# Two per-sample generated convolutions, each with a feed-forward block and residual

A Trainium2 kernel in raw Bass, and a series of changes to it. Each change is traced through the code, then its result is given.

The kernel runs two layers, one `nc.Block()` after the other, over `TURNS` = 8 turns of `TB` = 16 samples each. In a turn the tensor engine sums `SUBS` = 4 convolution groups into `bank[0]` to `bank[3]`, and the scalar and vector engines split each sum into a high and a low part for a feed-forward block: `Silu` gate and up products in layer 0, permuted `Gelu` heads in layer 1. `add_residual` then reads the output banks and adds them onto the tiles that hold the input rows, and the sync queue stores those tiles. Meanwhile `step` and `keep` build the next turn's convolution taps in six steps, and the last turn of layer 0 also prepares turn 0 of layer 1. Each engine has its own program, so within a block only the counts of semaphores such as `S.conv_ready`, `S.z_ready`, `S.kept`, `S.seed` and `S.out_ready` order the engines on shared banks and tiles.

## The inputs

The reference program's inputs, by name, type and shape:

~~~text
x: float32 [128, 32, 512]
cond_512: float32 [128, 64]
L0_cond_weights: float32 [4, 32, 32, 3]
L0_cond_biases: float32 [4, 32]
L0_cond_mod_w: float32 [4, 32, 64]
L0_cond_mod_b: float32 [4, 32]
L0_ffn_w_gate_up: float32 [2752, 512]
L0_ffn_w_down: float32 [512, 1376]
L1_cond_weights: float32 [4, 32, 32, 3]
L1_cond_biases: float32 [4, 32]
L1_cond_mod_w: float32 [4, 32, 64]
L1_cond_mod_b: float32 [4, 32]
L1_ffn_up: float32 [16, 32, 128]
L1_ffn_down: float32 [16, 128, 32]
L1_ffn_perm: int32 [512]
~~~

## The kernel

This version passes the check below. Parts that the changes do not touch are left out, as marked.

~~~python
from contextlib import ExitStack
import numpy as np
import concourse.bass as bass
from concourse import mybir
F32 = mybir.dt.float32
F32R = mybir.dt.float32r
I32 = mybir.dt.int32
ALU = mybir.AluOpType
ACT = mybir.ActivationFunctionType
BATCH, CH, LEN = 128, 32, 512
P = 128
J = 4
NBLK = LEN // J
STYLE = 64
KT = 3
LAYERS = 4
SCALE = float(1.0 / np.sqrt(CH * KT ** 2))
EPS = 1e-8
BLUR = [0.125, 0.375, 0.375, 0.125]
TB = 16
TOK = TB * CH
TURNS = BATCH // TB
GB = 4
GROUPS = BATCH // GB
SUBS = TB // GB
HB = TB // 2
HN = HB * CH
INNER = NBLK - 2
TQ, TL, TU = 5, 7, 9
WINDOWS = 3 * J
FF = 1376
FCH = [(c, min(P, FF - c)) for c in range(0, FF, P)]
NF = len(FCH)
HEADS, HM = 16, 128
HPQ = P // CH
SEG = 3
NX, N1, NY, NZ, NV, NVB = 12, 10, 17, 14, 12, 9
A0, A1, A2, A3, D3, D1, S2, S3 = range(8)
NTAB = 8
# ... lines 40 to 49 left out
class Sems:
    def __init__(self, ctx, nc, L):
        def sem(name):
            return ctx.enter_context(nc.semaphore(f"{name}_{L}"))
# ... lines 54 to 100 left out
E_DMAS = J * J
STEPS = 6
STEP_SQ, STEP_SUMS, STEP_TAB, STEP_A4 = 11, 12, 25, 26
STEP_LIFT = 36
STEP_STYLED = 47
# ... lines 106 to 126 left out
def build(nc, d, out):
    x1_dram = nc.dram_tensor("x1_scratch", [BATCH, CH, J, NBLK], F32, kind="Internal").ap()
    x_of = [d["x0"], x1_dram]
    y_of = [x1_dram, out]
    a4_dram = [nc.dram_tensor(f"a4_rows_{L}", [BATCH, CH], F32, kind="Internal").ap() for L in range(2)]
    edge_dram = [nc.dram_tensor(f"edge_rows_{L}", [2 * SEG, J, GROUPS, GB, CH], F32, kind="Internal").ap()
                 for L in range(2)]
    MM = nc.tensor.matmul
    V = nc.vector
    with ExitStack() as top:
        def sb(name, shape, dt=F32, c=top):
            return c.enter_context(nc.sbuf_tensor(name, shape, dt))
        bank = [top.enter_context(nc.psum_tensor(f"bank{i}", [P, 512], F32)) for i in range(8)]
        sems = [Sems(top, nc, L) for L in range(2)]
        zeroed = top.enter_context(nc.semaphore("zeroed"))
        pick_in = top.enter_context(nc.semaphore("pick_in"))
        zeros_ready = top.enter_context(nc.semaphore("zeros_ready"))
        pick_ready = top.enter_context(nc.semaphore("pick_ready"))
# ... lines 145 to 181 left out
        def by_layer(v):
            return v.rearrange("p (l n) -> p l n", l=LAYERS)
# ... lines 184 to 199 left out
        def load_styles(sp, L):
            S = sems[L]
# ... lines 202 to 204 left out
        def load_lifts(sp, L):
            S = sems[L]
            for dst, src in ((w2r[:], d["w2r"][L]), (coef[:], d["coef"]), (w4[:], d["w4"][L]),
                             (bias[:], d["bias"][L]), (ident[:], d["ident"]), (lift1, d["lift1"][L]),
                             (lift3a[:], d["lift3a"][L]), (lift3b[:], d["lift3b"][L])):
                sp.dma_start(dst, src).then_inc(S.lift_in, 16)
        N_STYLE, N_LIFT = 4, 8
        def load_a4(q, L, t):
# ... lines 213 to 221 left out
        def style_products(pe, L, b):
            pe.wait_ge(sems[L].style_in, 16 * N_STYLE)
            for l in range(LAYERS):
                last = MM(b[:, l * BATCH:(l + 1) * BATCH], modw[:, l, :], cond, start=True, stop=True)
            last.then_inc(sems[L].prods, 1)
        def style_sums(pe, L, b):
            pe.wait_ge(sems[L].vec, STEP_SQ)
            for l in range(LAYERS):
                last = MM(b[:, l * BATCH:(l + 1) * BATCH], wsq[:, l, :, :].rearrange("p r o -> p (r o)"),
                          sq[:, l, :], start=True, stop=True)
            last.then_inc(sems[L].prods, 1)
# ... lines 233 to 239 left out
        def style_factors_1(dve, L, link, b):
            S = sems[L]
# ... lines 242 to 254 left out
        def style_factors_2(dve, L, link, b):
            S = sems[L]
# ... lines 257 to 270 left out
        def style_factors_3(dve, L, link, b):
            S = sems[L]
# ... lines 273 to 294 left out
        def step(pe, L, t, n, banks):
            S = sems[L]
            a, b = banks
            hh, st = divmod(n, 3)
            if n > 0:
                pe.wait_ge(S.kept, STEPS * t + n)
            if st == 0:
                pe.wait_ge(S.seed, 4 * t + 2 * (hh + 1))
                MM(a[:, 0:HN], lift1[:, 0:P], r0, start=True, stop=True)
                last = MM(a[0:CH, HN:2 * HN], lift1[:, P:P + CH], r0, start=True, stop=True)
            if st == 1:
                la, lb = (x.rearrange("p a b -> p (a b)") for x in (lift2a[:], lift2b))
                for c0, at in ((0, 0), (3 * CH, HN)):
                    MM(a[:, at:at + HN], la[:, c0:c0 + P], h1a[:], start=True, stop=False)
                    last = MM(a[:, at:at + HN], lb[:, c0:c0 + P], h1b, start=False, stop=True)
            if st == 2:
                MM(a[:, 0:HN], lift3b[:, 0:P], h2b[:], start=True, stop=True)
                MM(a[:, HN:2 * HN], lift3a[:, 0:P], h2a[:], start=True, stop=False)
                MM(a[:, HN:2 * HN], lift3b[:, P:2 * P], h2b[:], start=False, stop=True)
                last = MM(b[0:CH, 0:HN], lift3a[:, P:P + CH], h2a[:], start=True, stop=True)
            last.then_inc(S.lifted, 1)
        def first_matrix(dve, L, t, hh):
            S = sems[L]
            f = tab[0:KT * CH, A3, bass.ds(t * TB + hh * HB, HB)].unsqueeze(2).to_broadcast([KT * CH, HB, CH])
            w = w4[:].unsqueeze(1).to_broadcast([KT * CH, HB, CH])
            V.tensor_tensor(r0.rearrange("p (b o) -> p b o", b=HB), w, f, ALU.mult).then_inc(S.seed, 1)
            dve.wait_ge(S.a4_in, 16 * t + 16)
            dve.wait_ge(S.seed, 4 * t + 2 * hh + 1)
            V.tensor_tensor(r0, r0, a4[:, hh * HN:(hh + 1) * HN], ALU.mult).then_inc(S.seed, 1)
        def keep(dve, L, t, n, banks):
            S = sems[L]
            a, b = banks
            hh, st = divmod(n, 3)
            dve.wait_ge(S.lifted, STEPS * t + n + 1)
            if st == 2 and not (isinstance(t, int) and t == 0 and hh == 0):
                dve.wait_ge(S.e_in[1 - hh], 16 * E_DMAS * t + 16 * E_DMAS * hh)
            tiles = {0: ((h1a[:], a, 0, P), (h1b, a, HN, CH)),
                     1: ((h2a[:], a, 0, P), (h2b[:], a, HN, P)),
                     2: ((h3[:, 0, :], a, 0, P), (h3[:, 1, :], a, HN, P), (h3[0:CH, 2, :], b, 0, CH))}[st]
            for dst, src, at, m in tiles:
                f = tab[0:m, (A2, A1, A0)[st], bass.ds(t * TB + hh * HB, HB)].unsqueeze(2).to_broadcast([m, HB, CH])
                last = V.tensor_tensor(dst.rearrange("p (b o) -> p b o", b=HB),
                                       src[0:m, at:at + HN].rearrange("p (b o) -> p b o", b=HB), f, ALU.mult)
            last.then_inc(S.kept, 1)
            if n == 0:
                first_matrix(dve, L, t, 1)
        def net_tiles(steps, one, two, ta, bd, e, banks, net_in):
            G = steps.groups
# ... lines 343 to 351 left out
        def net_products(pe, L, T, stage):
            S = sems[L]
            bd, at = T["bd"], T["steps"]
            G = at.groups
            banks = T["banks"][stage]
            def taps(dst, l, ks, moving):
                for n, (k, src) in enumerate(zip(ks, moving)):
                    last = MM(dst, bd[:, l * KT + k, :], src, start=(n == 0), stop=(n == len(ks) - 1))
                last.then_inc(S.net, 1)
            def win(t, g0, gn, a, n):
                return T[t][:, g0:g0 + gn, :, a:a + n].rearrange("p g s n -> p (g s) n")
            def cols(b, gn, n):
                return b[:, 0:gn * SEG * n].rearrange("p (g n) -> p g n", n=n)
            if stage == 1:
                pe.wait_ge(S.net_in, T["net_in"])
                pe.wait_ge(S.vec, at.x)
                for c, (g0, gn) in enumerate(at.one_chunks):
                    taps(cols(banks[c], gn, N1), 0, range(KT), [win("nx", g0, gn, k, N1) for k in range(KT)])
            if stage == 2:
                pe.wait_ge(S.vec, at.one)
                for c, (g0, gn) in enumerate(at.one_chunks):
                    taps(cols(banks[2 * c], gn, 9), 1, (0, 2), [win("n1", g0, gn, 1, 9), win("n1", g0, gn, 0, 9)])
                    taps(cols(banks[2 * c + 1], gn, 8), 1, (1,), [win("n1", g0, gn, 1, 8)])
            if stage == 3:
                pe.wait_ge(S.vec, at.z)
                for c, (g0, gn) in enumerate(at.v_chunks):
                    taps(cols(banks[c], gn, NV), 2, range(KT), [win("nz", g0, gn, k, NV) for k in range(KT)])
            if stage == 4:
                pe.wait_ge(S.vec, at.vb)
                dst = banks[0][:, 0:SEG * G * J].rearrange("p (s g j) -> p g s j", s=SEG, j=J)
                taps(dst, 3, range(KT), [T["nvb"][:, :, :, k:k + 7:2] for k in range(KT)])
            if stage == 5:
                pe.wait_ge(S.vec, at.o)
                for s in range(SEG):
                    last = nc.tensor.transpose(banks[0][0:G * J, s * P:(s + 1) * P],
                                               T["ta"][:, s * G * J:(s + 1) * G * J], ident[:])
                last.then_inc(S.net, 1)
        def net_values(dve, L, T, link, stage):
            S = sems[L]
            at = T["steps"]
            G = at.groups
            own = slice(at.g0, at.g0 + G)
            banks = T["banks"].get(stage)
            def evacuate(b, dst, g0, gn, n, fa_, fb_):
                src = b[:, 0:gn * SEG * n].rearrange("p (g s n) -> p g s n", g=gn, s=SEG)
                g = slice(at.g0 + g0, at.g0 + g0 + gn)
# ... lines 398 to 400 left out
                link(V.tensor_tensor(dst, dst, y, ALU.add))
            def blur(dst, src, n, gain):
                w = [src[:, :, :, t:t + n].rearrange("p g s n -> p (g s) n") for t in range(4)]
                o = dst[:, :, :, 0:n].rearrange("p g s n -> p (g s) n")
# ... lines 405 to 463 left out
        def net_left(pe, L, T, stage):
            at = T["steps"]
            pe.wait_ge(sems[L].vec, (at.x, at.one, at.y, at.v, at.o, at.edge)[stage])
        def store_edges(sp, L, T, stored):
            at = T["steps"]
            sp.wait_ge(sems[L].vec, at.edge)
            G = at.groups
# ... lines 471 to 485 left out
        def load_res(sp, L, t, s, res):
            NR = res.shape[1]
            x_rows = x_of[L].rearrange("b c j n -> (b c) (j n)")
            sp.dma_start(res[:, s % NR, :], x_rows[bass.ds(t * TOK + s * P, P), :]).then_inc(sems[L].res_in[s % NR], 16)
        def store_out(sp, L, t, s, res):
            NR = res.shape[1]
            y_rows = y_of[L].rearrange("b c j n -> (b c) (j n)")
            sp.wait_ge(sems[L].out_ready, SUBS * t + s + 1 + OUT0)
            sp.dma_start(y_rows[bass.ds(t * TOK + s * P, P), :], res[:, s % NR, :]).then_inc(sems[L].out_done[s % NR], 16)
        def reload_res(sp, L, t, s, res):
            NR = res.shape[1]
            if L == 0:
                sp.wait_ge(sems[L].ends_kept, SUBS * t + s + 1)
            sp.wait_ge(sems[L].out_done[s % NR], 16 * (SUBS // NR * t + s // NR + 1))
            load_res(sp, L, *((t, s + NR) if s + NR < SUBS else (t + 1, s + NR - SUBS)), res)
        def sync_turn(sp, L, t, res, edges=None):
            S = sems[L]
            NR = res.shape[1]
            sp.wait_ge(S.conv_ready, SUBS * t + SUBS)
            load_x(sp, L, t + 1)
            load_rows(sp, L, t + 1)
            for hh in range(2):
                sp.wait_ge(S.kept, STEPS * t + STEPS + 3 * (hh + 1))
                spread(sp, L, hh)
            if edges is not None:
                store_edges(sp, L, edges, 2)
            for s in range(SUBS):
                store_out(sp, L, t, s, res)
                reload_res(sp, L, t, s, res)
        def conv_bank(g):
            return bank[(g + 2) % SUBS]
        def convolve(pe, L, t, zero_rows=None):
            S = sems[L]
            pe.wait_ge(S.x_in, 16 * J * t + 16 * J)
            if zero_rows is None:
                pe.wait_ge(S.rows_in, 16 * J * t + 16 * J)
            for g in range(SUBS):
                if g % 2 == 0:
                    pe.wait_ge(S.e_in[g // 2], 16 * E_DMAS * t + 16 * E_DMAS)
                if g == 2 and L == 1 and not (isinstance(t, int) and t == 0):
                    pe.wait_ge(S.out_ready, SUBS * t - SUBS + 2 + OUT0)
                MM(conv_bank(g)[:, :], pick[:], rows[:, g, :] if zero_rows is None else zero_rows,
                   start=True, stop=False)
                for bb in range(GB):
                    b = GB * g + bb
                    dst = conv_bank(g)[0:INNER, P * bb:P * (bb + 1)].rearrange("p (j o) -> p j o", j=J)
                    for s in (-1, 0, 1):
                        last = MM(dst, xin[:, b, 1 + s:1 + s + INNER],
                                  taps_e[:, J * (1 - s):J * (2 - s), CH * b:CH * (b + 1)],
                                  start=False, stop=(bb == GB - 1 and s == 1 and zero_rows is None))
                if zero_rows is None:
                    last.then_inc(S.conv_ready, 1)
            if zero_rows is not None:
                pe.wait_ge(S.rows_in, 16 * J * t + 16 * J)
                for g in range(SUBS):
                    MM(conv_bank(g)[:, :], pick[:], rows[:, g, :], start=False, stop=True).then_inc(S.conv_ready, 1)
        def three(dst, w_hi, w_lo, m_hi, m_lo, first, final):
            MM(dst, w_hi, m_hi, start=first, stop=False)
            MM(dst, w_hi, m_lo, start=False, stop=False)
            return MM(dst, w_lo, m_hi, start=False, stop=final)
        def z_view(z, g):
            return z[:, :, P * g:P * (g + 1)].rearrange("p j (b o) -> p b j o", b=GB)
        def z_bank(g):
            return conv_bank(g)[:, :].rearrange("p (b j o) -> p b j o", b=GB, j=J)
        def z_high_parts(act, L, t, z_hi):
            for g in range(SUBS):
                act.wait_ge(sems[L].conv_ready, SUBS * t + g + 1)
                nc.scalar.activation(z_view(z_hi, g), z_bank(g), ACT.Copy).then_inc(sems[L].z_high, 1)
        def z_low_parts(dve, L, t, z_hi, z_lo):
            for g in range(SUBS):
                dve.wait_ge(sems[L].z_high, SUBS * t + g + 1)
                V.tensor_tensor(z_view(z_lo, g), z_bank(g), z_view(z_hi, g).bitcast(F32),
                                ALU.subtract).then_inc(sems[L].z_ready, 1)
        def add_residual(dve, L, t, res, banks, end=None):
            S = sems[L]
            NR = res.shape[1]
            for s in range(SUBS):
                dve.wait_ge(S.acc_ready, SUBS * t + s + 1)
                if end is not None and s >= 2:
                    dve.wait_ge(S.res_end_in, 16)
                    V.tensor_tensor(end[:, s % 2, :], banks[s][:, :], end[:, s % 2, :], ALU.add).then_inc(S.out_ready, 1)
                    continue
                dve.wait_ge(S.res_in[s % NR], 16 * (SUBS // NR * t + s // NR + 1))
                V.tensor_tensor(res[:, s % NR, :], banks[s][:, :], res[:, s % NR, :], ALU.add).then_inc(S.out_ready, 1)
        with ExitStack() as ctx:
            S, N = sems
# ... lines 572 to 592 left out
            with ExitStack() as pre:
# ... lines 594 to 597 left out
                T = net_tiles(NetSteps(0, GROUPS, STEP_STYLED, 0), before_rows[:], two, ta, bd, e,
# ... lines 599 to 610 left out
            N_GU = len(pieces)
# ... lines 612 to 615 left out
            BRIDGE = {1: {1: ("style", 0)}, 2: {1: ("style", 1)}, 3: {1: ("style", 2)}, 4: {1: ("net", 1)},
# ... lines 617 to 619 left out
            NT = (GROUPS // 2) * SEG
# ... lines 621 to 628 left out
            with nc.Block() as block:
                @block.sync
                def _(sp):
                    load_styles(sp, 0)
                    sp.dma_start(pick_raw, d["pick"]).then_inc(pick_in, 16)
                    load_lifts(sp, 0)
                    sp.dma_start(xe1[:], d["xe0"]).then_inc(S.net_in, 16)
# ... lines 636 to 654 left out
                    t = TURNS - 1
                    sp.wait_ge(S.conv_ready, SUBS * TURNS)
                    load_styles(sp, 1)
                    load_lifts(sp, 1)
# ... lines 659 to 667 left out
                    spread(sp, 1, 0)
                    sp.wait_ge(S.second_ready, NF * TURNS)
                    x_rows = x_of[0].rearrange("b c j n -> (b c) (j n)")
                    sp.dma_start(res_end[:], x_rows[t * TOK + 2 * P:(t + 1) * TOK, :]
# ... lines 672 to 677 left out
                def _(pool):
# ... lines 679 to 685 left out
                    def keep_ends(t, s, tile):
                        pool.wait_ge(S.out_ready, SUBS * t + s + 1 + OUT0)
                        tile = tile[:, s % 2, :].rearrange("p (j n) -> p n j", j=J)
                        ends = xe1[:, bass.ds(t * SUBS + s, 1), :, :]
# ... lines 690 to 699 left out
                def _(pe):
                    def gate_up(t, c, between=None):
                        i0, m = FCH[c]
                        if c >= 2:
                            pe.wait_ge(S.mul_done, NF * t + c - 1)
                        for which, ready in ((0, S.first_ready), (1, S.second_ready)):
                            if which == 1 and between is not None:
# ... lines 707 to 713 left out
                    def down(t, c):
                        i0, m = FCH[c]
                        pe.wait_ge(S.hid_ready, NF * t + c + 1)
                        for s in range(SUBS):
                            hi = hid_hi[0:m, c % 2, P * s:P * (s + 1)]
# ... lines 719 to 725 left out
                    def bridge(t, c, place):
                        kind, n = BRIDGE.get(c, {}).get(place, (None, 0))
                        if kind is not None:
                            pe.wait_ge(S.mul_done, NF * t + c)
                        if kind == "style":
                            (style_products, style_sums, style_flip)[n](pe, 1, pair(c + 1)[0])
                        if kind == "net":
                            net_products(pe, 1, T1, n)
                        if kind == "step":
                            step(pe, 1, 0, n, bridge_banks(c, n))
                    def bridge_left(c):
                        for kind, n in BRIDGE.get(c, {}).values():
                            if kind == "style":
                                pe.wait_ge(N.vec, (STEP_SQ, STEP_SUMS, STEP_A4)[n])
                            if kind == "net":
                                net_left(pe, 1, T1, n)
                            if kind == "step":
                                pe.wait_ge(N.kept, n + 1)
                    def turn(t, more):
                        pe.wait_ge(S.out_ready, SUBS * t + OUT0)
                        if more:
                            step(pe, 0, t + 1, 0, (bank[4], bank[5]))
                        pe.wait_ge(S.z_ready, SUBS * t + SUBS)
                        for c in range(NF):
                            if more and 2 <= c <= STEPS:
                                pe.wait_ge(S.kept, STEPS * t + STEPS + c)
                            if not more:
                                bridge_left(c - 1)
                                gate_up(t, c, lambda: bridge(t, c, 0))
                            else:
                                gate_up(t, c)
                            other = pair(c + 1)
                            if c >= 1:
                                pe.wait_ge(S.mul_done, NF * t + c)
                            if more and 1 <= c < STEPS:
                                step(pe, 0, t + 1, c, other)
                            if not more:
                                bridge(t, c, 1)
                            if c == 1 and more:
                                pe.wait_ge(S.kept, STEPS * t + STEPS + 1)
                            if c >= 1:
                                down(t, c - 1)
                        down(t, NF - 1)
                        pe.wait_ge(S.mul_done, NF * t + NF)
                        if more:
                            convolve(pe, 0, t + 1)
                        else:
                            bridge_left(NF - 1)
                            convolve(pe, 1, 0)
                    style_products(pe, 0, bank[0])
                    style_sums(pe, 0, bank[1])
                    style_flip(pe, 0, bank[2])
                    first = (bank[4], bank[5])
                    step(pe, 0, 0, 0, first)
                    step(pe, 0, 0, 1, first)
                    net_products(pe, 0, T, 1)
                    step(pe, 0, 0, 2, first)
# ... lines 783 to 799 left out
                def _(act):
# ... lines 801 to 805 left out
                    act.wait_ge(pick_in, 16)
                    nc.scalar.activation(pick[:], pick_raw, ACT.Copy).then_inc(pick_ready, 1)
                    style_root(act, 0)
                    for i, (src, hi, lo) in enumerate(pieces):
# ... lines 810 to 815 left out
                    act.wait_ge(zeroed, 1)
                    nc.scalar.activation(zero_rows, taps_e[CH:CH + 2 * SEG, 0, :], ACT.Copy).then_inc(zeros_ready, 1)
                    def turn(t, more):
                        if more:
                            act.wait_ge(S.seed, 4 * t + 4)
                            load_a4(act, 0, t + 1)
                        z_high_parts(act, 0, t, z_hi)
                        for c in range(NF):
                            m = FCH[c][1]
                            act.wait_ge(S.first_ready, NF * t + c + 1)
                            if c >= 2:
                                act.wait_ge(S.hid_ready, NF * t + c - 1)
                            nc.scalar.activation(hid[0:m, c % 2, :], pair(c)[0][0:m, :], ACT.Silu).then_inc(S.act_done, 1)
                            if not more and c == 2:
                                style_root(act, 1)
                    with act.Fori(0, TURNS - 1) as t:
                        turn(t, True)
                    turn(TURNS - 1, False)
                    act.wait_ge(S.second_ready, NF * TURNS)
                    for dst, src in ((prow_i[:], d["perm_row"].partition_broadcast(P)), (pcol_i[:], d["perm_col"]),
                                     (posrow[:], d["pos_row"].partition_broadcast(P)), (poscol[:], d["pos_col"])):
                        act.dma_start(dst, src).then_inc(N.piece_in[1], 16)
                    act.dma_start(stage[:], d["up"]).then_inc(N.piece_in[0], 16)
                    act.dma_start(bd_1[:], d["bd"][1]).then_inc(N.net_in, 16)
                    act.dma_start(hd[:], d["hd"]).then_inc(N.piece_in[2], 16)
                @block.vector
                def _(dve):
# ... lines 843 to 846 left out
                    first = (bank[4], bank[5])
                    dve.engine_nop().then_inc(S.out_ready, OUT0)
                    first_matrix(dve, 0, 0, 0)
                    style_factors_4(dve, 0, link)
# ... lines 851 to 876 left out
                    def hidden(t, c, m):
                        k = c % 2
                        if c >= 2:
                            dve.wait_ge(S.down_done, (NF - 1) * t + c - 1)
                        V.tensor_copy(hid_hi[0:m, k, :], hid[0:m, k, :]).then_inc(S.high_done, 1)
                        dve.wait_ge(S.high_done, NF * t + c + 1)
                        V.tensor_tensor(hid_lo[0:m, k, :], hid[0:m, k, :], hid_hi[0:m, k, :].bitcast(F32),
                                        ALU.subtract).then_inc(S.hid_ready, 1)
                    def turn(t, more):
                        if more:
                            first_matrix(dve, 0, t + 1, 0)
                        z_low_parts(dve, 0, t, z_hi, z_lo)
                        if more:
                            keep(dve, 0, t + 1, 0, (bank[4], bank[5]))
                        for c in range(NF):
                            m = FCH[c][1]
                            if not more:
                                bridge(c, 0)
                            dve.wait_ge(S.act_done, NF * t + c + 1)
                            dve.wait_ge(S.second_ready, NF * t + c + 1)
                            V.tensor_tensor(hid[0:m, c % 2, :], hid[0:m, c % 2, :], pair(c)[1][0:m, :],
                                            ALU.mult).then_inc(S.mul_done, 1)
                            dve.wait_ge(S.mul_done, NF * t + c + 1)
                            hidden(t, c, m)
                            other = pair(c + 1)
                            if more and 1 <= c < STEPS:
                                keep(dve, 0, t + 1, c, other)
                            if not more:
                                bridge(c, 1)
                        add_residual(dve, 0, t, res, bank[4:8], None if more else res_end)
# ... lines 907 to 909 left out
        with ExitStack() as ctx:
            B, S = sems
            sb("second_tiles", [P, second_bytes // 4], F32, ctx)
            res = sb("res1", [P, SUBS, TOK], F32, ctx)
            wide = (GROUPS // 2) * SEG
            one, two, ta = (sb(f"net_{n}_1", [P, w], F32, ctx)[:] for n, w in
                            (("one", wide * NY), ("two", wide * NZ), ("ta", wide * NZ)))
            e = sb("net_e_1", [GROUPS // 2 * J, 2 * SEG * P], F32R, ctx)[:]
            z_hi = sb("z_hi_1", [P, J, TOK], F32R, ctx)
            z_lo = sb("z_lo_1", [P, J, TOK], F32R, ctx)
            NH = 2 * HPQ
            STEP_AT = {0: 1, 2: 2, 6: 3, 9: 4, 13: 5}
            hid = sb("hid1", [P, NH, TOK], F32, ctx)
            tp = sb("tp", [3 * CH, NH, TOK], F32R, ctx)
            warm = sb("warm", [P, 1], F32, ctx)
            y_hi = sb("y_hi", [P, J, TOK], F32R, ctx)
            y_lo = sb("y_lo", [P, J, TOK], F32R, ctx)
            cbanks = (bank[6], bank[7])
            T2 = net_tiles(NetSteps(GROUPS // 2, GROUPS // 2, T1["steps"].edge, T1["steps"].p_end),
                           one, two, ta, bd_1[:], e, {1: cbanks[1:2], 2: cbanks, 3: cbanks, 4: cbanks[1:2],
                                                 5: cbanks[0:1]}, 32)
            NET_AT = {1: 1, 5: 2, 9: 3, 13: 4, 15: 5}
            STEP_AT_FIRST = {2: 1, 3: 2, 7: 3, 11: 4, 14: 5}
            obanks = (bank[0], bank[1], bank[6], bank[7])
            with nc.Block() as block:
                @block.sync
                def _(sp):
                    for s in range(2):
                        sp.wait_ge(B.out_done[s], 16 * (2 * TURNS))
                    for s in range(SUBS):
                        load_res(sp, 1, 0, s, res)
                    sync_turn(sp, 1, 0, res, T2)
                    with sp.Fori(1, TURNS - 1) as t:
                        sync_turn(sp, 1, t, res)
                    for s in range(SUBS):
                        store_out(sp, 1, TURNS - 1, s, res)
                    for s in range(SUBS):
                        sp.wait_ge(S.out_done[s], 16 * TURNS)
                @block.gpsimd
                def _(pool):
                    G = nc.gpsimd
                    for i in range(4):
                        h = slice(4 * i, 4 * i + 4)
                        pool.wait_ge(S.piece_hi, i + 1)
                        low = slice(2 * CH, 3 * CH)
                        G.tensor_tensor(up[low, h, :], stage[low, h, :], up_part[low, h, :].bitcast(F32),
                                        ALU.subtract).then_inc(S.piece_lo, 1)
                    pool.wait_ge(S.piece_in[1], 16 * 4)
                    pool.wait_ge(S.piece_lo, 4)
                    G.tensor_copy(pcol[:], pcol_i[:]).then_inc(S.onehot, 1)
                    pool.wait_ge(S.onehot, 1)
                    for j in range(J):
                        G.tensor_scalar(scatter[:, j, :], posrow[:], pcol[:, j:j + 1], None, ALU.is_equal).then_inc(S.onehot, 1)
                @block.tensor
                def _(pe):
                    def permute(t, q):
                        if q >= 2:
                            pe.wait_ge(S.t_ready, HEADS * t + HPQ * (q - 1))
                        dst = bank[q % 2][:, :]
                        for j in range(J):
                            w = gather[:, j, P * q:P * (q + 1)]
                            MM(dst, w, z_hi[:, j, :], start=(j == 0), stop=False)
                            last = MM(dst, w, z_lo[:, j, :], start=False, stop=(j == J - 1))
                        last.then_inc(S.perm_ready, 1)
                    def head_up(t, h):
                        pe.wait_ge(S.t_ready, HEADS * t + h + 1)
                        if h >= 2:
                            pe.wait_ge(S.act_done, HEADS * t + h - 1)
                        MM(bank[2 + h % 2][:, :], up[:, h, :], tp[:, h % NH, :],
                           start=True, stop=True).then_inc(S.first_ready, 1)
                    def heads_down(t, q):
                        pe.wait_ge(S.act_done, HEADS * t + HPQ * (q + 1))
                        if q >= 2:
                            pe.wait_ge(S.y_ready, J * t + q - 1)
                        for r in range(HPQ):
                            h = HPQ * q + r
                            last = MM(bank[4 + q % 2][CH * r:CH * (r + 1), :], hd[:, h, :], hid[:, h % NH, :],
                                      start=True, stop=True)
                        last.then_inc(S.sum_ready, 1)
                    def turn(t, more, first=False):
                        pe.wait_ge(S.out_ready, SUBS * t + OUT0)
                        if more and not first:
                            step(pe, 1, t + 1, 0, cbanks)
                        pe.wait_ge(S.z_ready, SUBS * t + SUBS)
                        if first:
                            pe.wait_ge(S.gathers, 1 + J)
                        permute(t, 0)
                        permute(t, 1)
                        if first:
                            step(pe, 1, t + 1, 0, cbanks)
                        if first:
                            pe.wait_ge(S.up_high, 4)
                            pe.wait_ge(S.piece_lo, 4)
                            pe.wait_ge(S.piece_in[2], 16)
                        for h in range(HEADS):
                            head_up(t, h)
                            if h in (3, 7):
                                permute(t, 2 + h // 4)
                            steps = STEP_AT_FIRST if first else STEP_AT
                            if first and (h in NET_AT or h in steps):
                                pe.wait_ge(S.kept, STEPS + 1 + sum(a < h for a in steps))
                                net_left(pe, 1, T2, sum(a < h for a in NET_AT))
                            if more and h in steps:
                                step(pe, 1, t + 1, steps[h], cbanks)
                            if first and h in NET_AT:
                                net_products(pe, 1, T2, NET_AT[h])
                            if h in (5, 9, 13):
                                heads_down(t, (h - 5) // 4)
                        if more:
                            pe.wait_ge(S.kept, STEPS * t + 2 * STEPS)
                        if first:
                            net_left(pe, 1, T2, 5)
                            pe.wait_ge(S.onehot, 1 + J)
                        for qs in ((0, 1), (2,), (3,)):
                            for q in qs:
                                pe.wait_ge(S.y_ready, J * t + q + 1)
                            for s in range(SUBS):
                                for q in qs:
                                    MM(obanks[s][:, :], y_hi[:, q, P * s:P * (s + 1)], scatter[:, q, :],
                                       start=(q == 0), stop=False)
                                    last = MM(obanks[s][:, :], y_lo[:, q, P * s:P * (s + 1)], scatter[:, q, :],
                                              start=False, stop=(q == J - 1))
                                if q == J - 1:
                                    last.then_inc(S.acc_ready, 1)
                            if qs == (0, 1):
                                heads_down(t, J - 1)
                        if more:
                            convolve(pe, 1, t + 1)
                    turn(0, True, True)
                    with pe.Fori(1, TURNS - 1) as t:
                        turn(t, True)
                    turn(TURNS - 1, False)
                def split_high(act, t, h):
                    src = bank[h // HPQ % 2][CH * (h % HPQ):CH * (h % HPQ + 1), :]
                    if h % HPQ == 0:
                        act.wait_ge(S.perm_ready, J * t + h // HPQ + 1)
                    if h >= NH:
                        act.wait_ge(S.first_ready, HEADS * t + h - NH + 1)
                    if h % 2 == 0:
                        nc.scalar.activation(tp[2 * CH:3 * CH, h % NH, :], src, ACT.Copy)
                    nc.scalar.activation(tp[0:CH, h % NH, :], src, ACT.Copy).then_inc(S.t_high, 1)
                def split_low(dve, t, h):
                    src = bank[h // HPQ % 2][CH * (h % HPQ):CH * (h % HPQ + 1), :]
                    high = tp[0:CH, h % NH, :].bitcast(F32)
                    dve.wait_ge(S.t_high, HEADS * t + h + 1)
                    last = V.tensor_tensor(tp[CH:2 * CH, h % NH, :], src, high, ALU.subtract)
                    if h % 2 == 1:
                        last = V.tensor_copy(tp[2 * CH:3 * CH, h % NH, :], high)
                    last.then_inc(S.t_ready, 1)
                @block.scalar
                def _(act):
                    for s in range(2):
                        act.wait_ge(B.out_done[s], 16 * (2 * TURNS))
                    def split_up():
                        act.wait_ge(S.piece_in[0], 16)
                        for i in range(4):
                            h = slice(4 * i, 4 * i + 4)
                            nc.scalar.activation(up_part[2 * CH:3 * CH, h, :], stage[2 * CH:3 * CH, h, :],
                                                 ACT.Copy).then_inc(S.piece_hi, 1)
                            nc.scalar.activation(up[0:2 * CH, h, :], stage[0:2 * CH, h, :], ACT.Copy).then_inc(S.up_high, 1)
                    def turn(t, more, first=False):
                        if more:
                            act.wait_ge(S.seed, 4 * t + 4)
                            load_a4(act, 1, t + 1)
                        nc.scalar.activation(warm[:], bias[:, 0:1], ACT.Gelu)
                        z_high_parts(act, 1, t, z_hi)
                        if first:
                            split_up()
                        for h in range(HPQ):
                            split_high(act, t, h)
                        for h in range(HEADS + 2):
                            if h < HEADS:
                                act.wait_ge(S.first_ready, HEADS * t + h + 1)
                                if h >= NH:
                                    act.wait_ge(S.sum_ready, J * t + h // HPQ - 1)
                                nc.scalar.activation(hid[:, h % NH, :], bank[2 + h % 2][:, :], ACT.Gelu).then_inc(S.act_done, 1)
                            if h + HPQ < HEADS:
                                split_high(act, t, h + HPQ)
                            if h >= 5 and h % 4 == 1:
                                q = (h - 5) // 4
                                act.wait_ge(S.sum_ready, J * t + q + 1)
                                nc.scalar.activation(y_hi[:, q, :], bank[4 + q % 2][:, :], ACT.Copy).then_inc(S.y_high, 1)
                    turn(0, True, True)
                    with act.Fori(1, TURNS - 1) as t:
                        turn(t, True)
                    turn(TURNS - 1, False)
                @block.vector
                def _(dve):
                    link = Link(dve, S.vec)
                    for s in range(2):
                        dve.wait_ge(B.out_done[s], 16 * (2 * TURNS))
                    link.done = T1["steps"].edge
                    dve.engine_nop().then_inc(S.out_ready, OUT0)
                    dve.wait_ge(S.piece_in[1], 16 * 4)
                    V.tensor_copy(prow[:], prow_i[:]).then_inc(S.gathers, 1)
                    dve.wait_ge(S.gathers, 1)
                    for j in range(J):
                        V.tensor_scalar(gather[:, j, :], prow[:], poscol[:, j:j + 1], None, ALU.is_equal).then_inc(S.gathers, 1)
                    def turn(t, more, first=False):
                        if more and not first:
                            first_matrix(dve, 1, t + 1, 0)
                        z_low_parts(dve, 1, t, z_hi, z_lo)
                        if first:
                            first_matrix(dve, 1, t + 1, 0)
                            net_values(dve, 1, T2, link, 0)
                        if more and not first:
                            keep(dve, 1, t + 1, 0, cbanks)
                        for h in range(HPQ):
                            split_low(dve, t, h)
                        if first:
                            keep(dve, 1, t + 1, 0, cbanks)
                        for h in range(HEADS + 2):
                            steps = STEP_AT_FIRST if first else STEP_AT
                            if more and h in steps:
                                keep(dve, 1, t + 1, steps[h], cbanks)
                            if first and h in NET_AT:
                                net_values(dve, 1, T2, link, NET_AT[h])
                            if h + HPQ < HEADS:
                                split_low(dve, t, h + HPQ)
                            if h >= 5 and h % 4 == 1:
                                q = (h - 5) // 4
                                dve.wait_ge(S.y_high, J * t + q + 1)
                                V.tensor_tensor(y_lo[:, q, :], bank[4 + q % 2][:, :], y_hi[:, q, :].bitcast(F32),
                                                ALU.subtract).then_inc(S.y_ready, 1)
                        add_residual(dve, 1, t, res, obanks)
                    turn(0, True, True)
                    with dve.Fori(1, TURNS - 1) as t:
                        turn(t, True)
                    turn(TURNS - 1, False)
def layouts(x, cond_512, w, perm, L1_ffn_up, L1_ffn_down, L0_ffn_w_gate_up, L0_ffn_w_down):
# ... lines 1140 to 1146 left out
    for weights, biases, mod_w, mod_b in w:
        per["modw"].append(np.tile(mod_w.transpose(2, 0, 1), (1, 1, J)))
        per["modb"].append(np.tile(mod_b.T, (J, 1)))
        per["bias"].append(np.tile(biases.T, (GB, 1)))
# ... lines 1151 to 1163 left out
        per["w2r"].append(np.tile(weights[1].transpose(1, 2, 0), (J, 1, 1)))
# ... lines 1165 to 1193 left out
    a["up"] = np.tile(L1_ffn_up.transpose(1, 0, 2), (3, 1, 1))
# ... lines 1195 to 1200 left out
def kernel(x, cond_512, L0_cond_weights, L0_cond_biases, L0_cond_mod_w, L0_cond_mod_b, L0_ffn_w_gate_up,
# ... lines 1202 to 1213 left out
    for name, v in arrays.items():
        v = np.ascontiguousarray(v)
        ins[f"in_{name}"] = v
        d[name] = nc.dram_tensor(f"in_{name}", v.shape, mybir.dt.from_np(v.dtype), kind="ExternalInput").ap()
    out = nc.dram_tensor("out_y", [BATCH, CH, J, NBLK], F32, kind="ExternalOutput").ap()
# ... lines 1219 to 1223 left out
~~~

## The check

Each version is built for the chip and then run in the instruction-level simulator with its race detector on. The run must end, and the outputs must be finite and agree with the reference within bounds. A version can fail by a data race (a PSUM bank conflict among them), a semaphore race, a deadlock, NaN or inf, wrong values, a read of memory that it has not written, or a refusal by the build. The simulator fills memory that was never written with NaN and refuses most reads of bytes that still belong to an earlier tile.

## Change 1, to the kernel above

~~~diff
--- before.py
+++ after.py
@@ -522,7 +522,7 @@
             for g in range(SUBS):
                 if g % 2 == 0:
                     pe.wait_ge(S.e_in[g // 2], 16 * E_DMAS * t + 16 * E_DMAS)
-                if g == 2 and L == 1 and not (isinstance(t, int) and t == 0):
+                if g == 2 and L == 1 and not isinstance(t, int):
                     pe.wait_ge(S.out_ready, SUBS * t - SUBS + 2 + OUT0)
                 MM(conv_bank(g)[:, :], pick[:], rows[:, g, :] if zero_rows is None else zero_rows,
                    start=True, stop=False)
~~~

The wait on `S.out_ready` before group 2 of layer 1's `convolve` is now emitted only when `t` is a loop variable, not for any Python integer. Two things are to be checked: whether `convolve(pe, 1, 1)` starts on `bank[0]` and `bank[1]` only after turn 0's `add_residual` has read them, and whether `convolve(pe, 1, 0)` needs no `S.out_ready` wait of its own.

Layer 1's first tensor turn is `turn(0, True, True)`, so its closing call `convolve(pe, 1, t + 1)` gets the Python integer 1 and no `S.out_ready` wait is emitted. `conv_bank(2)` is `bank[0]`. In the same turn `add_residual(dve, 1, t, res, obanks)` reads `bank[0]` at `s` = 0 and raises `S.out_ready` to `OUT0` + 1. Before group 2 the tensor engine waits for `S.x_in`, `S.rows_in` and `S.e_in`; `sync_turn` calls `load_x`, `load_rows` and `spread` ahead of `store_out`, its first wait on `S.out_ready`. The scatter's last wait, `S.y_ready` at 4, covers the vector engine up to the final `y_lo` subtraction, which stands just before `add_residual`. The add's read of `bank[0]` is therefore unordered with the `start=True` matmul.

`convolve(pe, 1, 0)` skipped the wait already. The adds before it are layer 0's, on `bank[4:8]`, while it writes banks 2, 3, 0 and 1, so it needs none.

The Trainium skill's page "PSUM — Partial Sum Buffer" makes such a read and write of one bank a collision, so turn 0 races on `bank[0]`.

Verdict: it fails with a data race.

Result: the version failed with a data race.

~~~text
PsumBankConflict: PSUM bank conflict (core 0): PE WRITE(bank0) and the earlier DVE READ(bank0) both use PSUM bank 0, partitions 0-31, and nothing orders them: the earlier instruction is DVE instruction #751 and engine PE is only synchronized with DVE instructions through #750. Two engines may not access one 2048-byte PSUM bank within the same 32-partition quadrant at the same time, reads included and whether or not their bytes overlap (here partitions 0-127 on DVE and 0-127 on PE): the bank is one single-ported RAM per partition and the hardware does not arbitrate. On trn2 the NEFF runs to completion and NRT reports TRAINIUM_NC_ERROR_TYPE_PSUM_COLLISION (NRT_EXEC_COMPLETED_WITH_ERR, code 1004), a colliding read can return corrupted data and a colliding Activation or DVE write is mostly dropped; measured for every pairing of a PE write, an Activation read or write and a DVE read or write in one block, clean across quadrants and across banks. Order the two with a semaphore wait, or put them on different banks. (neuron-cc's scheduler fences such pairs, in a pass concourse does not run; Tile serializes the accesses to each PSUM bank.)
[cut]
~~~

## Change 2, to the kernel above

~~~diff
--- before.py
+++ after.py
@@ -512,8 +512,6 @@
             for s in range(SUBS):
                 store_out(sp, L, t, s, res)
                 reload_res(sp, L, t, s, res)
-        def conv_bank(g):
-            return bank[(g + 2) % SUBS]
         def convolve(pe, L, t, zero_rows=None):
             S = sems[L]
             pe.wait_ge(S.x_in, 16 * J * t + 16 * J)
@@ -522,13 +520,11 @@
             for g in range(SUBS):
                 if g % 2 == 0:
                     pe.wait_ge(S.e_in[g // 2], 16 * E_DMAS * t + 16 * E_DMAS)
-                if g == 2 and L == 1 and not (isinstance(t, int) and t == 0):
-                    pe.wait_ge(S.out_ready, SUBS * t - SUBS + 2 + OUT0)
-                MM(conv_bank(g)[:, :], pick[:], rows[:, g, :] if zero_rows is None else zero_rows,
+                MM(bank[g][:, :], pick[:], rows[:, g, :] if zero_rows is None else zero_rows,
                    start=True, stop=False)
                 for bb in range(GB):
                     b = GB * g + bb
-                    dst = conv_bank(g)[0:INNER, P * bb:P * (bb + 1)].rearrange("p (j o) -> p j o", j=J)
+                    dst = bank[g][0:INNER, P * bb:P * (bb + 1)].rearrange("p (j o) -> p j o", j=J)
                     for s in (-1, 0, 1):
                         last = MM(dst, xin[:, b, 1 + s:1 + s + INNER],
                                   taps_e[:, J * (1 - s):J * (2 - s), CH * b:CH * (b + 1)],
@@ -538,7 +534,7 @@
             if zero_rows is not None:
                 pe.wait_ge(S.rows_in, 16 * J * t + 16 * J)
                 for g in range(SUBS):
-                    MM(conv_bank(g)[:, :], pick[:], rows[:, g, :], start=False, stop=True).then_inc(S.conv_ready, 1)
+                    MM(bank[g][:, :], pick[:], rows[:, g, :], start=False, stop=True).then_inc(S.conv_ready, 1)
         def three(dst, w_hi, w_lo, m_hi, m_lo, first, final):
             MM(dst, w_hi, m_hi, start=first, stop=False)
             MM(dst, w_hi, m_lo, start=False, stop=False)
@@ -546,7 +542,7 @@
         def z_view(z, g):
             return z[:, :, P * g:P * (g + 1)].rearrange("p j (b o) -> p b j o", b=GB)
         def z_bank(g):
-            return conv_bank(g)[:, :].rearrange("p (b j o) -> p b j o", b=GB, j=J)
+            return bank[g][:, :].rearrange("p (b j o) -> p b j o", b=GB, j=J)
         def z_high_parts(act, L, t, z_hi):
             for g in range(SUBS):
                 act.wait_ge(sems[L].conv_ready, SUBS * t + g + 1)
@@ -770,7 +766,6 @@
                         if more:
                             convolve(pe, 0, t + 1)
                         else:
-                            bridge_left(NF - 1)
                             convolve(pe, 1, 0)
                     style_products(pe, 0, bank[0])
                     style_sums(pe, 0, bank[1])
@@ -1001,8 +996,9 @@
                             pe.wait_ge(S.up_high, 4)
                             pe.wait_ge(S.piece_lo, 4)
                             pe.wait_ge(S.piece_in[2], 16)
-                        for h in range(HEADS):
-                            head_up(t, h)
+                        for h in range(HEADS + 2):
+                            if h < HEADS:
+                                head_up(t, h)
                             if h in (3, 7):
                                 permute(t, 2 + h // 4)
                             steps = STEP_AT_FIRST if first else STEP_AT
@@ -1013,27 +1009,26 @@
                                 step(pe, 1, t + 1, steps[h], cbanks)
                             if first and h in NET_AT:
                                 net_products(pe, 1, T2, NET_AT[h])
-                            if h in (5, 9, 13):
+                            if h >= 5 and h % 4 == 1:
                                 heads_down(t, (h - 5) // 4)
                         if more:
                             pe.wait_ge(S.kept, STEPS * t + 2 * STEPS)
                         if first:
                             net_left(pe, 1, T2, 5)
                             pe.wait_ge(S.onehot, 1 + J)
-                        for qs in ((0, 1), (2,), (3,)):
-                            for q in qs:
-                                pe.wait_ge(S.y_ready, J * t + q + 1)
+                        for qs in (range(J - 1), range(J - 1, J)):
                             for s in range(SUBS):
                                 for q in qs:
+                                    if s == 0:
+                                        pe.wait_ge(S.y_ready, J * t + q + 1)
                                     MM(obanks[s][:, :], y_hi[:, q, P * s:P * (s + 1)], scatter[:, q, :],
                                        start=(q == 0), stop=False)
                                     last = MM(obanks[s][:, :], y_lo[:, q, P * s:P * (s + 1)], scatter[:, q, :],
                                               start=False, stop=(q == J - 1))
                                 if q == J - 1:
                                     last.then_inc(S.acc_ready, 1)
-                            if qs == (0, 1):
-                                heads_down(t, J - 1)
                         if more:
+                            pe.wait_ge(S.out_ready, SUBS * t + 2 + OUT0)
                             convolve(pe, 1, t + 1)
                     turn(0, True, True)
                     with pe.Fori(1, TURNS - 1) as t:
@@ -1089,8 +1084,7 @@
                                 q = (h - 5) // 4
                                 act.wait_ge(S.sum_ready, J * t + q + 1)
                                 nc.scalar.activation(y_hi[:, q, :], bank[4 + q % 2][:, :], ACT.Copy).then_inc(S.y_high, 1)
-                    turn(0, True, True)
-                    with act.Fori(1, TURNS - 1) as t:
+                    with act.Fori(0, TURNS - 1) as t:
                         turn(t, True)
                     turn(TURNS - 1, False)
                 @block.vector
~~~

Convolution moves to `bank[g]`, `bridge_left(NF - 1)` goes, layer 1's head, scatter and `S.out_ready` ordering changes, and its scalar block loops from turn 0. Two things are to be checked: whether `convolve` writes `bank[0]` and `bank[1]` only after `add_residual` has read them, and whether scalar still issues every `S.piece_hi` and `S.up_high` increment that other engines wait for.

`add_residual` reads `obanks[0]` and `obanks[1]`, which are `bank[0]` and `bank[1]`, and each add raises `S.out_ready` by one. The tensor engine now waits for `SUBS * t + 2 + OUT0` before `convolve(pe, 1, t + 1)`, so both adds of turn `t` are complete before any group is opened. This place holds, for turn 0 as well.

`S.piece_hi` and `S.up_high` are raised only in `split_up`, four times each, and scalar's `turn` calls it only `if first:`. The loop calls `turn(t, True)` from 0, so `first` is False in every turn and both counts stay at 0.

In turn 0 the scalar engine issues `split_high` for heads 0 to 3, then waits for `S.first_ready` at 1. That increment belongs to `head_up(0, 0)`, which the tensor engine reaches only after `pe.wait_ge(S.up_high, 4)`. Nothing else raises `S.first_ready`. The Pool engine stands at `S.piece_hi` 1, and the vector engine at `S.t_high` 5 with 4 counted, because `split_high` of head 4 is behind scalar's wait. No engine can move.

Verdict: it deadlocks.

Result: the version deadlocked.

~~~text
DeadlockException: Deadlock detected!
simulate(): machine quiescent with 17 timeline(s) still parked — deadlock:
  core 0 I-2992: parked on SemWait { wait: SyncWait { sync_type: semaphore, id: 178, ant_name: Some("kept_1"), wait_mode: sem_ge_imm, wait_value: Some(9), wait_reg: None }, receive_overhead_ns: 0 }
  core 0 I-3230: parked on SemWait { wait: SyncWait { sync_type: semaphore, id: 158, ant_name: Some("piece_hi_1"), wait_mode: sem_ge_imm, wait_value: Some(1), wait_reg: None }, receive_overhead_ns: 35 }
  core 0 I-3232: parked on DeviceAcquire { device: Engine { engine: Pool, component: WAIT_STAGE }, role: OTHER, parts: DeviceParts { mask: 65535, mode: 0 } }
  core 0 I-3234: parked on DeviceAcquire { device: Engine { engine: Pool, component: WAIT_STAGE }, role: OTHER, parts: DeviceParts { mask: 65535, mode: 0 } }
[cut]
~~~

## Change 3, to the kernel above

~~~diff
--- before.py
+++ after.py
@@ -522,13 +522,11 @@
             for g in range(SUBS):
                 if g % 2 == 0:
                     pe.wait_ge(S.e_in[g // 2], 16 * E_DMAS * t + 16 * E_DMAS)
-                if g == 2 and L == 1 and not (isinstance(t, int) and t == 0):
-                    pe.wait_ge(S.out_ready, SUBS * t - SUBS + 2 + OUT0)
-                MM(conv_bank(g)[:, :], pick[:], rows[:, g, :] if zero_rows is None else zero_rows,
+                MM(bank[g][:, :], pick[:], rows[:, g, :] if zero_rows is None else zero_rows,
                    start=True, stop=False)
                 for bb in range(GB):
                     b = GB * g + bb
-                    dst = conv_bank(g)[0:INNER, P * bb:P * (bb + 1)].rearrange("p (j o) -> p j o", j=J)
+                    dst = bank[g][0:INNER, P * bb:P * (bb + 1)].rearrange("p (j o) -> p j o", j=J)
                     for s in (-1, 0, 1):
                         last = MM(dst, xin[:, b, 1 + s:1 + s + INNER],
                                   taps_e[:, J * (1 - s):J * (2 - s), CH * b:CH * (b + 1)],
~~~

The opening and tap matmuls of `convolve` now write `bank[g]` and its `S.out_ready` wait is removed, while `z_bank` and the closing `zero_rows` matmul keep `conv_bank(g)`. Two things are to be checked: whether layer 1's `add_residual` has read `bank[0]` and `bank[1]` before `convolve` overwrites them, and whether `z_bank(g)` names the bank that group `g` was summed in.

In layer 1 `obanks[0]` and `obanks[1]` are `bank[0]` and `bank[1]`, and `convolve(pe, 1, t + 1)` now opens groups 0 and 1 there. Before group 0 it waits for `S.x_in`, `S.rows_in` and `S.e_in[0]`, whose loads `sync_turn` issues ahead of `store_out`. The tensor engine asks for that turn's adds only in the next turn, with `pe.wait_ge(S.out_ready, SUBS * t + OUT0)`. So layer 1's adds are unprotected, which is one fault.

`z_bank(0)` is still `conv_bank(0)`, which is `bank[2]`, while group 0 is summed in `bank[0]`. In layer 0, `convolve(pe, 0, t + 1)` finishes group 0 and raises `S.conv_ready` to `SUBS * (t + 1) + 1`. That releases `z_high_parts` at `g` = 0, and the scalar engine reads `bank[2]`. The tensor engine opens group 2 in `bank[2]` after `S.e_in[1]` alone, with no wait on that read.

This read and write of `bank[2]` are unordered. Layer 0's block runs before layer 1's scatter, so this conflict is met before the one on the adds.

Verdict: it fails with a data race.

Result: the version failed with a data race.

~~~text
PsumBankConflict: PSUM bank conflict (core 0): PE WRITE(bank2) and the earlier Activation READ(bank2) both use PSUM bank 2, partitions 0-31, and nothing orders them: the earlier instruction is Activation instruction #91 and engine PE is only synchronized with Activation instructions through #89. Two engines may not access one 2048-byte PSUM bank within the same 32-partition quadrant at the same time, reads included and whether or not their bytes overlap (here partitions 0-127 on Activation and 0-127 on PE): the bank is one single-ported RAM per partition and the hardware does not arbitrate. On trn2 the NEFF runs to completion and NRT reports TRAINIUM_NC_ERROR_TYPE_PSUM_COLLISION (NRT_EXEC_COMPLETED_WITH_ERR, code 1004), a colliding read can return corrupted data and a colliding Activation or DVE write is mostly dropped; measured for every pairing of a PE write, an Activation read or write and a DVE read or write in one block, clean across quadrants and across banks. Order the two with a semaphore wait, or put them on different banks. (neuron-cc's scheduler fences such pairs, in a pass concourse does not run; Tile serializes the accesses to each PSUM bank.)
[cut]
~~~

## Change 4, to the kernel above

This one passes the check and is taken as given; later changes start from it.

~~~diff
--- before.py
+++ after.py
@@ -512,8 +512,6 @@
             for s in range(SUBS):
                 store_out(sp, L, t, s, res)
                 reload_res(sp, L, t, s, res)
-        def conv_bank(g):
-            return bank[(g + 2) % SUBS]
         def convolve(pe, L, t, zero_rows=None):
             S = sems[L]
             pe.wait_ge(S.x_in, 16 * J * t + 16 * J)
@@ -522,13 +520,11 @@
             for g in range(SUBS):
                 if g % 2 == 0:
                     pe.wait_ge(S.e_in[g // 2], 16 * E_DMAS * t + 16 * E_DMAS)
-                if g == 2 and L == 1 and not (isinstance(t, int) and t == 0):
-                    pe.wait_ge(S.out_ready, SUBS * t - SUBS + 2 + OUT0)
-                MM(conv_bank(g)[:, :], pick[:], rows[:, g, :] if zero_rows is None else zero_rows,
+                MM(bank[g][:, :], pick[:], rows[:, g, :] if zero_rows is None else zero_rows,
                    start=True, stop=False)
                 for bb in range(GB):
                     b = GB * g + bb
-                    dst = conv_bank(g)[0:INNER, P * bb:P * (bb + 1)].rearrange("p (j o) -> p j o", j=J)
+                    dst = bank[g][0:INNER, P * bb:P * (bb + 1)].rearrange("p (j o) -> p j o", j=J)
                     for s in (-1, 0, 1):
                         last = MM(dst, xin[:, b, 1 + s:1 + s + INNER],
                                   taps_e[:, J * (1 - s):J * (2 - s), CH * b:CH * (b + 1)],
@@ -538,7 +534,7 @@
             if zero_rows is not None:
                 pe.wait_ge(S.rows_in, 16 * J * t + 16 * J)
                 for g in range(SUBS):
-                    MM(conv_bank(g)[:, :], pick[:], rows[:, g, :], start=False, stop=True).then_inc(S.conv_ready, 1)
+                    MM(bank[g][:, :], pick[:], rows[:, g, :], start=False, stop=True).then_inc(S.conv_ready, 1)
         def three(dst, w_hi, w_lo, m_hi, m_lo, first, final):
             MM(dst, w_hi, m_hi, start=first, stop=False)
             MM(dst, w_hi, m_lo, start=False, stop=False)
@@ -546,7 +542,7 @@
         def z_view(z, g):
             return z[:, :, P * g:P * (g + 1)].rearrange("p j (b o) -> p b j o", b=GB)
         def z_bank(g):
-            return conv_bank(g)[:, :].rearrange("p (b j o) -> p b j o", b=GB, j=J)
+            return bank[g][:, :].rearrange("p (b j o) -> p b j o", b=GB, j=J)
         def z_high_parts(act, L, t, z_hi):
             for g in range(SUBS):
                 act.wait_ge(sems[L].conv_ready, SUBS * t + g + 1)
@@ -770,7 +766,6 @@
                         if more:
                             convolve(pe, 0, t + 1)
                         else:
-                            bridge_left(NF - 1)
                             convolve(pe, 1, 0)
                     style_products(pe, 0, bank[0])
                     style_sums(pe, 0, bank[1])
@@ -918,7 +913,7 @@
             z_hi = sb("z_hi_1", [P, J, TOK], F32R, ctx)
             z_lo = sb("z_lo_1", [P, J, TOK], F32R, ctx)
             NH = 2 * HPQ
-            STEP_AT = {0: 1, 2: 2, 6: 3, 9: 4, 13: 5}
+            STEP_AT = {1: 1, 4: 2, 6: 3, 9: 4, 11: 5}
             hid = sb("hid1", [P, NH, TOK], F32, ctx)
             tp = sb("tp", [3 * CH, NH, TOK], F32R, ctx)
             warm = sb("warm", [P, 1], F32, ctx)
@@ -1001,8 +996,9 @@
                             pe.wait_ge(S.up_high, 4)
                             pe.wait_ge(S.piece_lo, 4)
                             pe.wait_ge(S.piece_in[2], 16)
-                        for h in range(HEADS):
-                            head_up(t, h)
+                        for h in range(HEADS + 2):
+                            if h < HEADS:
+                                head_up(t, h)
                             if h in (3, 7):
                                 permute(t, 2 + h // 4)
                             steps = STEP_AT_FIRST if first else STEP_AT
@@ -1013,27 +1009,26 @@
                                 step(pe, 1, t + 1, steps[h], cbanks)
                             if first and h in NET_AT:
                                 net_products(pe, 1, T2, NET_AT[h])
-                            if h in (5, 9, 13):
+                            if h >= 5 and h % 4 == 1:
                                 heads_down(t, (h - 5) // 4)
                         if more:
                             pe.wait_ge(S.kept, STEPS * t + 2 * STEPS)
                         if first:
                             net_left(pe, 1, T2, 5)
                             pe.wait_ge(S.onehot, 1 + J)
-                        for qs in ((0, 1), (2,), (3,)):
-                            for q in qs:
-                                pe.wait_ge(S.y_ready, J * t + q + 1)
+                        for qs in (range(J - 1), range(J - 1, J)):
                             for s in range(SUBS):
                                 for q in qs:
+                                    if s == 0:
+                                        pe.wait_ge(S.y_ready, J * t + q + 1)
                                     MM(obanks[s][:, :], y_hi[:, q, P * s:P * (s + 1)], scatter[:, q, :],
                                        start=(q == 0), stop=False)
                                     last = MM(obanks[s][:, :], y_lo[:, q, P * s:P * (s + 1)], scatter[:, q, :],
                                               start=False, stop=(q == J - 1))
                                 if q == J - 1:
                                     last.then_inc(S.acc_ready, 1)
-                            if qs == (0, 1):
-                                heads_down(t, J - 1)
                         if more:
+                            pe.wait_ge(S.out_ready, SUBS * t + 2 + OUT0)
                             convolve(pe, 1, t + 1)
                     turn(0, True, True)
                     with pe.Fori(1, TURNS - 1) as t:
~~~

## Change 5, on top of change 4

~~~diff
--- before.py
+++ after.py
@@ -913,7 +913,7 @@
             z_hi = sb("z_hi_1", [P, J, TOK], F32R, ctx)
             z_lo = sb("z_lo_1", [P, J, TOK], F32R, ctx)
             NH = 2 * HPQ
-            STEP_AT = {1: 1, 4: 2, 6: 3, 9: 4, 11: 5}
+            STEP_AT = {0: 1, 2: 2, 6: 3, 9: 4, 13: 5}
             hid = sb("hid1", [P, NH, TOK], F32, ctx)
             tp = sb("tp", [3 * CH, NH, TOK], F32R, ctx)
             warm = sb("warm", [P, 1], F32, ctx)
@@ -1105,14 +1105,11 @@
                             first_matrix(dve, 1, t + 1, 0)
                         z_low_parts(dve, 1, t, z_hi, z_lo)
                         if first:
-                            first_matrix(dve, 1, t + 1, 0)
                             net_values(dve, 1, T2, link, 0)
-                        if more and not first:
+                        if more:
                             keep(dve, 1, t + 1, 0, cbanks)
                         for h in range(HPQ):
                             split_low(dve, t, h)
-                        if first:
-                            keep(dve, 1, t + 1, 0, cbanks)
                         for h in range(HEADS + 2):
                             steps = STEP_AT_FIRST if first else STEP_AT
                             if more and h in steps:
~~~

`STEP_AT` gets other head positions, and layer 1's first vector turn drops its own `first_matrix` call and runs `keep` for step 0 before the `split_low` loop. Two things are to be checked: whether `S.seed` reaches the count that `step(pe, 1, 1, 0)` waits for, and whether `keep` ahead of `split_low` forms no circular wait with the tensor engine's `permute` and `step`.

`step(pe, 1, 1, 0)` waits for `S.seed` at 4 * 1 + 2 = 6. Each `first_matrix` call raises the count by two, and turn 0's two calls make 4, the number scalar's `act.wait_ge(S.seed, 4 * t + 4)` asks for in turn 0. In the first vector turn the call at the top requires `not first`, and the one under `if first:` is removed. The other source of turn 1's increments is `first_matrix(dve, L, t, 1)` at the end of `keep` for `n == 0`. So `S.seed` stands at 4 when the step needs 6.

`keep(dve, 1, 1, 0)` first waits for `S.lifted` at 6 + 0 + 1 = 7, which that step raises. `permute` waits on `S.t_ready` only for `q >= 2`, and the step follows `permute(t, 1)`, so placing `keep` before `split_low` alone closes nothing.

With the missing pair the circle closes: the tensor engine holds at `S.seed` 4 of 6, the vector engine at `S.lifted` 6 of 7, and the next `S.seed` increments stand behind that wait. `split_low` and `head_up` never run, so scalar stays at `S.first_ready` 1 and sync at `S.kept` 9.

Verdict: it deadlocks.

Result: the version deadlocked.

~~~text
DeadlockException: Deadlock detected!
simulate(): machine quiescent with 27 timeline(s) still parked — deadlock:
  core 0 I-2992: parked on SemWait { wait: SyncWait { sync_type: semaphore, id: 178, ant_name: Some("kept_1"), wait_mode: sem_ge_imm, wait_value: Some(9), wait_reg: None }, receive_overhead_ns: 0 }
  core 0 I-3267: parked on DeviceAcquire { device: Engine { engine: PE, component: WAIT_STAGE }, role: OTHER, parts: DeviceParts { mask: 65535, mode: 0 } }
  core 0 I-3267: parked on SemWait { wait: SyncWait { sync_type: semaphore, id: 176, ant_name: Some("seed_1"), wait_mode: sem_ge_imm, wait_value: Some(6), wait_reg: None }, receive_overhead_ns: 29 }
  core 0 I-3268: parked on DeviceAcquire { device: Engine { engine: PE, component: WAIT_STAGE }, role: OTHER, parts: DeviceParts { mask: 65535, mode: 0 } }
[cut]
~~~
